# A change to a kernel

A Trainium2 kernel in Tile. Each change is traced through the code before it is run; then its result is given, and at the end why.

## The inputs

The reference program's inputs, by name, type and shape:

~~~text
x: float32 [6250, 256]
src: int32 [100000]
dst: int32 [100000]
edge_weight: float32 [100000]
L0_gnn_W0: float32 [256, 256]
L0_gnn_b0: float32 [256]
L0_gnn_g0: float32 [256]
L0_gnn_beta0: float32 [256]
L0_gnn_W1: float32 [256, 256]
L0_gnn_b1: float32 [256]
L0_gnn_g1: float32 [256]
L0_gnn_beta1: float32 [256]
L0_ffn_Wr: float32 [256, 8]
L0_ffn_br: float32 [8]
L0_ffn_ln_g: float32 [8, 256]
L0_ffn_ln_b: float32 [8, 256]
L0_ffn_W1: float32 [8, 256, 1024]
L0_ffn_b1: float32 [8, 1024]
L0_ffn_W2: float32 [8, 1024, 256]
L0_ffn_b2: float32 [8, 256]
L1_gnn_W_self: float32 [256, 256]
L1_gnn_b_self: float32 [256]
L1_gnn_W_msg: float32 [256, 256]
L1_gnn_b_msg: float32 [256]
L1_gnn_ln_gamma: float32 [256]
L1_gnn_ln_beta: float32 [256]
L1_ffn_attention_mask: float32 [8, 1, 1, 512]
L1_ffn_wr: float32 [256, 1]
L1_ffn_br: float32 [1]
L1_ffn_w1: float32 [256, 1024]
L1_ffn_b1: float32 [1024]
L1_ffn_w2: float32 [1024, 256]
L1_ffn_b2: float32 [256]
~~~

## The kernel

This version passes the check below. Parts that the changes do not touch are left out, as marked.

~~~python
from contextlib import ExitStack
import concourse.bass as bass
import concourse.tile as tile
from concourse import mybir
F32 = mybir.dt.float32
F16 = mybir.dt.float16
I32 = mybir.dt.int32
AF = mybir.ActivationFunctionType
OP = mybir.AluOpType
AX = mybir.AxisListType
PSUM = bass.MemoryType.PSUM
SYNC = mybir.DependencyInfo(mybir.DependencyClass.Sync, mybir.DependencyReason.DATA)
N = 6250
D = 256
E = 100000
P = 128
NB = 49
NPAD = NB * P
SB = 256
NI = 25
R = 18
NR = (E + R - 1) // R
JG = 7
NJG = NB // JG
IC = NI * R
SX = 16.0
SW = 64.0
EPS = 1e-5
FAR = 16384
NE = 8
HID = 1024
TB = 256
REG = NPAD + TB
NBLK = 56
ROW = 2 * D + 8
NPERM = NE * REG + TB
WC1 = 2 * 2 * HID + 24
WCOL = WC1 + 8 * 2 * D + D
C2 = (E + P - 1) // P
KK = N // 2 - 1
LEAD = 7
HOTJ = 5
REST = 42
ATB = 5
PARTS = [0], [1, 2], [3, 4, 5, 6]
PRE = -60
OT = 8
# ... lines 48 to 53 stand in the diff
def bc(ap, shape):
    return ap.to_broadcast(shape)
def bc_rows(ap, n):
    return bass.AP(tensor=ap.tensor, offset=ap.offset, ap=[[0, n], [1, ap.shape[1]]])
class K:
    def __init__(self, ctx, tc, A):
        self.ctx, self.tc, self.nc, self.A = ctx, tc, tc.nc, A
        self.ed, self.lin, self.rows = {}, {}, {}
    def pool(self, name, bufs=1, psum=False):
        if psum:
            return self.tc.tile_pool(name=name, bufs=bufs, space=PSUM)
        return self.tc.tile_pool(name=name, bufs=bufs)
    def consts(self):
        nc = self.nc
        cp = self.cp
        def iota(name, shape, pattern, base, cm, dt):
            f = cp.tile(shape, F32, name=name + "f")
            nc.gpsimd.iota(f, pattern=pattern, base=base, channel_multiplier=cm,
                           allow_small_or_imprecise_dtypes=True)
            if dt == F32:
                return f
            h = cp.tile(shape, F16, name=name)
            nc.vector.tensor_copy(h, f)
            return h
# ... lines 78 to 95 left out
    def rsqrt(self, out, var, n, eps, scale=1.0):
        nc = self.nc
        t = self.wk.tile([P, n], F32, name=f"rs{n}")
        s2 = 1.0 / (scale * scale)
        nc.vector.tensor_scalar(t, var, s2, eps * s2, op0=OP.mult, op1=OP.add)
        nc.gpsimd.tensor_tensor(out, t, self.mhalf[:, :n], op=OP.pow)
    def norm0(self, g, pool, low):
# ... lines 103 to 107 left out
        st = pool.tile([P, JG, 6], F32, name="st0")
        mv = pool.tile([P, JG, 2], F32, name="mv0")
        for c in range(JG):
            nc.vector.bn_stats(st[:, c, :], xb[:, c, :])
            yield 3
        for c in range(JG):
            nc.vector.bn_aggr(mv[:, c, :], st[:, c, :])
        yield 2
        t = pool.tile([P, JG], F32, name="t0")
        s2 = 1.0 / (SX * SX)
        nc.vector.tensor_scalar(t, mv[:, :, 1], s2, EPS * s2, op0=OP.mult, op1=OP.add)
        rs = pool.tile([P, JG], F32, name="rs0")
        yield 2
        nc.gpsimd.tensor_tensor(rs, t, self.mhalf[:, :JG], op=OP.pow)
        yield 6
        nm = pool.tile([P, JG], F32, name="nm0")
        nc.vector.scalar_tensor_tensor(nm, mv[:, :, 0], -1.0, rs, op0=OP.mult, op1=OP.mult)
        yield 2
        xf = pool.tile([P, JG, D], F32, name="xf", bufs=1)
        for c in range(JG):
            j = g * JG + c
            ap = dict(bias=nm[:, c:c + 1], scale=rs[:, c:c + 1])
            nc.scalar.activation(xf[:, c, :], xb[:, c, :], AF.Identity, **ap)
            nc.scalar.activation(self.x0hl[:, j, 0:D], xb[:, c, :], AF.Identity, **ap)
# ... lines 132 to 134 left out
    def windows(self, pool):
        nc, A = self.nc, self.A
        NH = A["heads"].shape[1]
        hi = pool.tile([P, NH], I32, name="hi")
        nc.sync.dma_start(hi, A["heads"])
        yield
        hb = pool.tile([P, NH], I32, name="hb")
        nc.vector.tensor_scalar(hb, hi, 7, None, op0=OP.arith_shift_right)
        for gs in PARTS:
# ... lines 144 to 155 left out
            idx = pool.tile([P, n], I32, name=f"idx{n}")
# ... lines 157 to 179 left out
    def edges(self, g, pool, late):
# ... lines 181 to 183 left out
        ti = pool.tile([P, JG, R], I32, name="ti")
        tj = pool.tile([P, JG, R], I32, name="tj")
# ... lines 186 to 260 left out
    def split(self, out_hi, out_lo, src, scale, tmp):
        nc = self.nc
        nc.vector.tensor_scalar(out_hi, src, scale, None, op0=OP.mult)
        nc.vector.scalar_tensor_tensor(out_lo, src, scale, out_hi, op0=OP.mult, op1=OP.subtract)
    def lin_weights(self, pool, tmp, name, scale):
# ... lines 266 to 272 left out
        self.split(h[:, :, 0, :], h[:, :, 1, :], f, scale, tmp)
    def row2(self, pool, tmp, names, scale):
# ... lines 275 to 286 left out
        self.split(hi, lo, f, scale, tmp)
# ... lines 288 to 298 left out
    def setup(self, big, tw):
# ... lines 300 to 314 left out
        for n in ("w0t", "w1t"):
            yield from self.lin_weights(big, tw, n, SW)
            yield 6
        for n, s in (("b0", SX * SW), ("b1", SX * SW), ("eb2", SW)):
            yield from self.row2(big if n != "eb2" else tw, tw, [n], s)
# ... lines 320 to 324 left out
        nc.vector.tensor_scalar(t[:, :, 10:12], t[:, :, 10:12], SX, None, op0=OP.mult)
# ... lines 326 to 348 left out
    def p4_pools(self, ctx):
        self.pa = ctx.enter_context(self.pool("pa", 2, True))
        self.p4 = ctx.enter_context(self.pool("p4", 1, True))
        self.px = ctx.enter_context(self.pool("px4", 1, True))
        self.pf = ctx.enter_context(self.pool("pf", 2, True))
        self.py = ctx.enter_context(self.pool("py", 1, True))
        self.w4 = ctx.enter_context(self.pool("w4", 1))
# ... lines 356 to 364 left out
    def build(self, i, g, d, s):
# ... lines 366 to 368 left out
        at = self.wa.tile([P, JG, SB], F16, name="at", bufs=ATB)
        for t in range(JG):
# ... lines 371 to 373 left out
            if t % 2 or t == JG - 1:
                nc.scalar.copy(at[:, t - t % 2:t + 1, 0:w], p[:, 0:t % 2 + 1, 0:w])
            if t == JG - 1:
                nc.sync.dma_start(self.AT[i, :, js, 0:w], at[:, :, 0:w])
            yield at
    def apply(self, i, j, first, last, at, xhl, extra, acc):
        nc = self.nc
        for h in range(min(2, NB - 2 * i)):
            w = at[:, j % JG, h * P:(h + 1) * P]
# ... lines 383 to 403 left out
    def linear(self, uT, W, brow):
        nc = self.nc
        ph = self.bank(1, (D,))
        nc.tensor.matmul(ph, self.ones, brow, start=True, stop=False)
        for k in range(2):
            for a, b in ((0, 0), (0, 1), (1, 0)):
                nc.tensor.matmul(ph, uT[:, a, k, :], W[:, k, b, :], start=False, stop=(k == 1 and a == 1))
        return ph
    def stats(self, ph, eps, s=""):
        nc, wp = self.nc, self.wp
        st = wp.tile([P, 6], F32, name="st" + s)
        mv = wp.tile([P, 2], F32, name="mv" + s)
        nc.vector.bn_stats(st, ph)
        nc.vector.bn_aggr(mv, st)
        t = wp.tile([P, 1], F32, name="ve" + s)
        nc.vector.tensor_scalar(t, mv[:, 1:2], eps, None, op0=OP.add)
        return t, mv
    def spread(self, todo, n, gen, slots):
        for k in slots:
            todo.setdefault(n + k, []).append(gen)
    def run_todo(self, todo, n=None):
        for m in (sorted(todo) if n is None else [n]):
            for f in todo.pop(m, []):
# ... lines 427 to 429 left out
    def graph(self, big, ewx):
        nc = self.nc
        todo = {}
# ... lines 433 to 435 left out
        self.Ew = ew.tile([P, NB, 2 * R], I32, name="Ew")
# ... lines 437 to 442 left out
        tiles = [(p, i, j) for p in range(last + 1) for i in range(NI) for j in parts[p]]
# ... lines 444 to 447 left out
        def steps(gen, k=999):
            for _ in range(k):
# ... lines 450 to 459 left out
        for _ in range(10):
# ... lines 461 to 463 left out
        for _ in self.edges(0, pool, False):
            pass
        self.at(todo, PRE + 4, win)
        self.at(todo, PRE + 5, norm)
        for t in range(JG):
            self.at(todo, PRE + 5 * t, self.bucket(0, t, pool, po, pr0, False))
        for p in range(last):
            k, m = len(PARTS[p + 1]), begin[p + 1] - begin[p]
            for q, g in enumerate(PARTS[p + 1]):
                for t in range(JG):
                    n = begin[p] + (m - REST) * (q * JG + t) // (k * JG)
                    if t == 0:
                        self.at(todo, max(n - 20, -20), self.edges(g, pool, True))
                    self.at(todo, n, self.bucket(g, t, pool, po, pr, True))
                self.at(todo, begin[p] + q * (m - 120) // k, self.norm0(g, n0, nc.gpsimd))
        for n in range(PRE, 0):
            self.tick(todo, n)
        pre.close()
        self.at(todo, 5, self.setup(big, bk.enter_context(self.pool("tw"))))
        ats = {}
        def builds():
            todo = [(i, j // JG) for p, i, j in tiles if j % JG == 0]
            hot = [self.hots(*todo.pop(0))]
            for p, i, j in tiles:
                if j % JG == 0:
                    b = self.build(i, j // JG, *hot.pop())
                if j % JG == HOTJ and todo:
                    hot.append(self.hots(*todo.pop(0)))
# ... lines 492 to 494 left out
        for _ in range(LEAD):
            next(b, None)
        for n, (p, i, j) in enumerate(tiles):
# ... lines 498 to 501 left out
            if j == parts[p][0]:
                acc = [self.pu.tile([P, D + 2], F32, name=f"acc{h}") for h in range(2)]
                for h in range(nt(i)):
                    if p < last:
                        self.at(todo, n + len(parts[p]) + 1 + 3 * h, self.partial(2 * i + h, acc[h], p))
                    else:
                        self.spread(todo, n + len(parts[p]) + 14 * h, self.post_a(2 * i + h, acc[h], True), self.SLOTS_A)
            next(b, None)
            self.apply(i, j, j == parts[p][0], j == parts[p][-1], ats[i, j // JG], self.x0hl, 1, acc)
            self.tick(todo, n)
# ... lines 512 to 514 left out
        def load(k):
            if k < NI * NJG:
                i, g = divmod(k, NJG)
                w = min(SB, NPAD - i * SB)
                at = self.wa.tile([P, JG, SB], F16, name="at", bufs=ATB)
                nc.sync.dma_start(at[:, :, 0:w], self.AT[i, :, g * JG:(g + 1) * JG, 0:w])
                ats[i, g] = at
        for k in range(ATB - 1):
            load(k)
        prep = self.prep_experts()
        for k in range(NI * NB):
            n = n0 + k
            i, j = divmod(k, NB)
            if j == 0:
                acc = [self.pu.tile([P, D + 2], F32, name=f"acc{h}") for h in range(2)]
                for h in range(nt(i)):
                    self.spread(todo, n + NB + 24 * h, self.post_b(2 * i + h, acc[h]), self.SLOTS_B)
            if j % JG == 0:
                load(k // JG + ATB - 1)
            self.apply(i, j, j == 0, j == NB - 1, ats[i, j // JG], self.x1hl, 0, acc)
            self.tick(todo, n)
            if k % 14 == 0:
                next(prep, None)
        while todo:
            n += 1
            self.tick(todo, n)
        for _ in prep:
# ... lines 542 to 547 left out
    def post_a(self, blk, acc, part=False):
# ... lines 549 to 551 left out
        if part:
            pa = [wp.tile([P, D + 1], F32, name="xr", bufs=2 * len(PARTS) - 2) for _ in PARTS[1:]]
# ... lines 554 to 573 left out
        ph = self.linear(uT, self.lin["w0t"], self.rows["b0"])
        yield
        t, mv = self.stats(ph, EPS * (SX * SW) ** 2)
        yield
        rs = wp.tile([P, 1], F32, name="rs")
        nc.gpsimd.tensor_tensor(rs, t, self.mhalf[:, :1], op=OP.pow)
        yield
        hn = wp.tile([P, D], F32, name="hn")
        nc.vector.tensor_scalar(hn, ph, mv[:, 0:1], rs, op0=OP.subtract, op1=OP.mult)
        yield
        nc.gpsimd.tensor_mul(hn, hn, self.g0)
        nc.gpsimd.tensor_add(hn, hn, self.be0)
        yield
        hh = wp.tile([P, D], F32, name="h")
        nc.scalar.activation(hh, hn, AF.Silu)
        nc.scalar.activation(self.x1hl[:, blk, 0:D], hh, AF.Copy, scale=SX)
        hs = wp.tile([P, D], F32, name="hs")
        nc.scalar.activation(hs, hh, AF.Copy, scale=SX)
        nc.gpsimd.tensor_sub(self.x1hl[:, blk, D:2 * D], hs, self.x1hl[:, blk, 0:D])
        nc.sync.dma_start(self.H1F[blk * P:(blk + 1) * P, :], hs)
    def post_b(self, blk, acc):
# ... lines 595 to 610 left out
        ph = self.linear(uT, self.lin["w1t"], self.rows["b1"])
        yield
        t, mv = self.stats(ph, EPS * (SX * SW) ** 2)
        yield
        rs = wp.tile([P, 1], F32, name="rs")
        nc.gpsimd.tensor_tensor(rs, t, self.mhalf[:, :1], op=OP.pow)
        yield
        hn = wp.tile([P, D], F32, name="hn")
        nc.vector.tensor_scalar(hn, ph, mv[:, 0:1], rs, op0=OP.subtract, op1=OP.mult)
        yield
        nc.gpsimd.tensor_mul(hn, hn, self.g1)
        nc.gpsimd.tensor_add(hn, hn, self.be1)
        yield
        hh = wp.tile([P, D], F32, name="h")
        nc.scalar.activation(hh, hn, AF.Silu)
# ... lines 626 to 630 left out
        t, mv = self.stats(x1, EPS, "b")
        yield
        rs = wp.tile([P, 1], F32, name="rsb")
        nc.gpsimd.tensor_tensor(rs, t, self.mhalf[:, :1], op=OP.pow)
        yield
        nm = wp.tile([P, 1], F32, name="nm")
        nc.vector.scalar_tensor_tensor(nm, mv[:, 0:1], -1.0, rs, op0=OP.mult, op1=OP.mult)
        xt = wp.tile([P, D], F32, name="xt")
        nc.scalar.activation(xt, x1, AF.Identity, bias=nm, scale=rs)
        yield
        t, mv = self.stats(xt, EPS, "c")
        rs = wp.tile([P, 1], F32, name="rsc")
        nc.gpsimd.tensor_tensor(rs, t, self.mhalf[:, :1], op=OP.pow)
# ... lines 644 to 648 left out
        xT = wp.tile([P, 2, P], F32, name="xT")
        nc.scalar.copy(xT, pX)
        rs2 = wp.tile([P, 1], F32, name="rs2")
        nc.vector.tensor_scalar(rs2, rs, SX, None, op0=OP.mult)
        nm = wp.tile([P, 1], F32, name="nmc")
        nc.vector.scalar_tensor_tensor(nm, mv[:, 0:1], -1.0, rs2, op0=OP.mult, op1=OP.mult)
        xn = wp.tile([P, D], F32, name="xn")
        nc.scalar.activation(xn, xt, AF.Identity, bias=nm, scale=rs2)
        yield
        pr = self.bank(2, (24,))
        for k in range(2):
            nc.tensor.matmul(pr[:, 0:8], xT[:, k, :], self.Wr[:, k, :], start=(k == 0), stop=(k == 1))
# ... lines 661 to 683 left out
        nc.scalar.activation(th, dl, AF.Tanh, scale=0.5)
# ... lines 685 to 691 left out
        pi = wp.tile([P, 2], I32, name="pi", bufs=3)
# ... lines 693 to 698 left out
        for k in range(2):
            nc.gpsimd.memset(self.spacer, 0.0)
            st = nc.gpsimd.indirect_dma_start(
                out=self.PERM, out_offset=bass.IndirectOffsetOnAxis(ap=pi[:, k:k + 1], axis=0),
                in_=rf, in_offset=None)
            if self.scat and k:
                self.tc.declare_no_dep(st.ins, self.scat[-1].ins, reason="rows of another expert")
            if len(self.scat) > 1:
                self.tc.add_manual_dep(st.ins, self.scat[-2].ins.name, SYNC, reason="one scatter at a time may be open")
            self.scat.append(st)
# ... lines 709 to 729 left out
    def block_map(self, pool, ps):
# ... lines 731 to 733 left out
        ri = pool.tile([P, 8], I32, name="rbi")
# ... lines 735 to 740 left out
        ci = pool.tile([P, 8], I32, name="ci")
# ... lines 742 to 769 left out
        self.ebi = self.cp.tile([P, NBLK], I32, name="ebi")
        nc.vector.tensor_copy(self.ebi, self.ebf)
        self.roi = self.cp.tile([P, NBLK], I32, name="roi")
        nc.vector.tensor_copy(self.roi, ro)
    def experts(self):
        nc, tc = self.nc, self.tc
        W, XR, XT, HH, IDX, WT = {}, {}, {}, {}, {}, {}
        def load(b):
            if b >= NBLK:
                return
            e = nc.sync.value_load(self.ebi[0:1, b:b + 1], min_val=0, max_val=NE - 1)
            r = nc.sync.value_load(self.roi[0:1, b:b + 1], min_val=0, max_val=NE * REG)
            XR[b] = self.wx.tile([P, 2, ROW // 2], F32, name="xrw", bufs=4)
            nc.sync.dma_start(XR[b], self.PERM[bass.ds(r, TB), :].rearrange("(m p) c -> p m c", p=P))
            for n, (o, m) in enumerate(((0, WC1), (WC1, WCOL))):
                w = self.wx.tile([P, (m - o) // 2], F32, name=f"wt{n}", bufs=3)
                W[b, n] = w.bitcast(F16)
                nc.sync.dma_start(w, self.WPK[bass.ds(e, 1), :, o // 2:m // 2].rearrange("e p c -> p (e c)"))
        def turn(b):
# ... lines 789 to 798 left out
            XT[b] = self.wx.tile([P, 2, 2, TB], F16, name="xT", bufs=2)
            gb = W[b, 0][:, 4 * HID + 16:WC1].bitcast(F32)
            xe = self.wx.tile([P, 2, TB], F32, name="xe")
            for k in range(2):
                nc.scalar.activation(xe[:, k, :], pT[:, 0, k, :], AF.Identity, bias=gb[:, 2 + k:3 + k],
                                     scale=gb[:, k:k + 1])
# ... lines 805 to 820 left out
            IDX[b] = self.wx.tile([P, 2], I32, name="ti", bufs=3)
            nc.vector.tensor_scalar(IDX[b], z, -1.0, None, op0=OP.add)
        def hidden(b):
            w = W[b, 0]
            bias = w[:, 4 * HID:WC1].bitcast(F32)
            HH[b] = self.wx.tile([P, 2, 8, TB], F16, name="hh", bufs=2)
            for c in range(0, 8, 2):
                ph = self.ph.tile([P, 2, TB], F32, name="ph")
                hf = self.wx.tile([P, 2, TB], F32, name="hf", bufs=3)
                for d in range(2):
                    n = 0
                    for k in range(2):
                        for a, q in ((0, 0), (0, 1), (1, 0)):
                            o = (k * 2 + q) * HID + (c + d) * P
                            nc.tensor.matmul(ph[:, d, :], w[:, o:o + P], XT[b][:, a, k, :], start=(n == 0), stop=(n == 5))
                            n += 1
                for d in range(2):
                    nc.scalar.activation(hf[:, d, :], ph[:, d, :], AF.Gelu, bias=bias[:, c + d:c + d + 1],
                                         scale=1.0 / (SX * SW))
# ... lines 840 to 844 left out
                py = self.py.tile([P, D], F32, name="py")
# ... lines 846 to 856 left out
        load(0)
        load(1)
        turn(0)
        prep = self.prep4()
        for b in range(NBLK + 1):
            if b < NBLK:
                load(b + 2)
# ... lines 864 to 868 left out
        for _ in prep:
            pass
    def prep4(self):
        nc, A, b4, tw = self.nc, self.A, self.b4, self.tw4
        self.srci = b4.tile([P, C2], I32, name="srci")
        nc.sync.dma_start(self.srci, A["src2"])
        yield
        di = tw.tile([P, C2], I32, name="di")
# ... lines 877 to 886 left out
        self.wrv, self.brv = self.vec(b4, "wrv"), self.vec(b4, "brv")
# ... lines 888 to 890 left out
        yield from self.row2(b4, tw, ["bself", "bmsg"], SX * SW)
        yield
        yield from self.row2(b4, tw, ["fb2"], SW)
# ... lines 894 to 915 left out
        yield from self.flag2(tw)
        self.ws = b4.tile([P, NB], F32, name="ws")
        self.mask = b4.tile([P, NB], F32, name="mask")
    def norm2(self):
        nc = self.nc
        self.wk = self.w2
        for g in range(NB // JG):
# ... lines 923 to 925 left out
            st = self.w2.tile([P, JG, 6], F32, name="st2")
            mv = self.w2.tile([P, JG, 2], F32, name="mv2")
            for c in range(JG):
                nc.vector.bn_stats(st[:, c, :], xb[:, c, :])
                nc.vector.bn_aggr(mv[:, c, :], st[:, c, :])
            rs = self.w2.tile([P, JG], F32, name="rs2")
            self.rsqrt(rs, mv[:, :, 1], JG, EPS, SX)
            nm = self.w2.tile([P, JG], F32, name="nm2")
            nc.vector.scalar_tensor_tensor(nm, mv[:, :, 0], -1.0, rs, op0=OP.mult, op1=OP.mult)
            xf = self.w2.tile([P, JG, D], F32, name="xf2", bufs=2)
            for c in range(JG):
                nc.scalar.activation(xf[:, c, :], xb[:, c, :], AF.Identity, bias=nm[:, c:c + 1], scale=rs[:, c:c + 1])
# ... lines 938 to 948 left out
    def flag2(self, pool):
# ... lines 950 to 954 left out
        for c in range(C2):
# ... lines 956 to 960 left out
            else:
                runs.append([c, c + 1, v])
# ... lines 963 to 970 left out
        nc.vector.tensor_tensor(hi, self.dstf, hi, op=OP.is_lt)
        yield
        nc.vector.tensor_mul(lo, lo, hi)
        yield
        nc.vector.tensor_scalar(hi, self.dstf, float(FAR), None, op0=OP.is_equal)
        yield
        nc.vector.tensor_add(lo, lo, hi)
        yield
        nc.vector.tensor_mul(hi, self.w8, self.w8)
        yield
        nc.vector.tensor_scalar(hi, hi, (SU * WMAX) ** 2, None, op0=OP.is_lt)
        yield
        nc.vector.tensor_mul(lo, lo, hi)
        yield
        c = pool.tile([P, 1], F32, name="fc2")
        nc.vector.tensor_reduce(c, lo, op=OP.add, axis=AX.X)
        ch = pool.tile([P, 1], F16, name="fh2")
        nc.vector.tensor_copy(ch, c)
        yield
        pf = self.pk.tile([P, 1], F32, name="pc")
        nc.tensor.matmul(pf, self.ones, ch, start=True, stop=True)
        yield
        self.fl2 = self.cp.tile([P, 1], I32, name="fl2")
# ... lines 994 to 1007 stand in the diff
            nc.vector.tensor_mul(s, s, v)
            yield 1
            nc.vector.scalar_tensor_tensor(out, s, 1.5, y, op0=OP.add, op1=OP.mult)
            yield 1
# ... lines 1012 to 1021 stand in the diff
        assert not todo or min(todo) >= n
        for gen in todo.pop(n, []):
# ... lines 1024 to 1033 stand in the diff
            G = {"g": g, "n": n, "done": 0, "b0": sum(self.GS[:g])}
            blocks += [(G, q) for q in range(n)]
        if agg is not None:
            for j, (G, q) in enumerate(blocks):
                if q == 0:
                    gen = self.group(G)
                    next(gen)
                u = self.w4.tile([P, D], F32, name="u4", bufs=2)
                nc.sync.dma_start(u, agg[j * P:(j + 1) * P, 0:D])
                nc.vector.tensor_scalar(u, u, SU, None, op0=OP.mult)
                for _ in self.post2(G, q, u):
                    pass
                if q == G["n"] - 1:
                    for _ in gen:
                        pass
            for _ in self.select(self.w4, psum, lambda: True):
                pass
            with self.pool("fs") as fs:
                for _ in self.finish(fs, lambda: True, lambda: True):
                    pass
            return
        wctx = ExitStack()
        wr = wctx.enter_context(self.pool("wr"))
        rng = [self.chunk_range(j) for j in range(NB)]
        raw, ring, todo = {}, {}, {}
        nxt = [0, 0]
        def gathers(upto):
            while nxt[0] < min(upto, C2):
                c = nxt[0]
                raw[c] = wr.tile([P, D], F32, name="raw", bufs=RAW)
                nc.gpsimd.indirect_dma_start(out=raw[c], out_offset=None, in_=self.XN2,
                                             in_offset=bass.IndirectOffsetOnAxis(ap=self.srci[:, c:c + 1], axis=0))
                nxt[0] += 1
        def weighted(upto):
            while nxt[1] < min(upto, C2):
                c = nxt[1]
                gathers(c + RAW)
                t, w, f = wr.tile([P, 2, D], F16, name="rows", bufs=RING), self.w8[:, c:c + 1], raw.pop(c)
                nc.scalar.activation(t[:, 0, :], f, AF.Copy, scale=w)
                nc.vector.scalar_tensor_tensor(t[:, 1, :], f, w, t[:, 0, :], op0=OP.mult, op1=OP.subtract)
                ring[c] = t
                nxt[1] += 1
        hot = {}
        def onehots():
            for j in range(NB):
                lo, hi = rng[j]
                dr = self.w4.tile([P, 32], F16, name="dr", bufs=3)
                nc.vector.tensor_scalar(dr[:, 0:hi - lo], self.dstf[:, lo:hi], float(-P * j), None, op0=OP.add)
                for c0 in range(lo, hi, OT):
                    T = min(OT, hi - c0)
                    d = self.w4.tile([P, P, OT], F16, name="d4", bufs=HOTS + 2)
                    nc.vector.tensor_tensor(d[:, :, 0:T], bc(dr[:, None, c0 - lo:c0 - lo + T], [P, P, T]),
                                            self.iotaO[:, :, 0:T], op=OP.is_equal)
                    hot[j, c0] = d
                    yield
        hots = onehots()
        for _ in range(HOTS):
            next(hots)
        n = 0
        weighted(rng[0][1])
        for j, (G, q) in enumerate(blocks):
            if q == 0:
                gen = self.group(G)
                next(gen)
            lo, hi = rng[j]
            nhi = rng[j + 1][1] if j + 1 < NB else C2
            pa = self.pa.tile([P, D], F32, name="pa4")
            end = n + hi - lo
            self.at(todo, n, self.post2(G, q, pa, hi - lo + 2))
            if q == G["n"] - 1:
                self.at(todo, end + 12, gen)
            for c in range(lo, hi):
                if (c - lo) % OT == 0:
                    next(hots, None)
                    d = hot.pop((j, c))
                weighted(hi + -(-(nhi - hi) * (c - lo + 1) // (hi - lo)))
                for a in range(2):
                    nc.tensor.matmul(pa, d[:, :, (c - lo) % OT], ring[c][:, a, :], start=(c == lo and a == 0),
                                     stop=(c == hi - 1 and a == 1))
                self.tick(todo, n)
                n += 1
        wctx.close()
        self.tail = True
        with self.pool("fs") as fs:
            self.at(todo, n, self.select(self.w4, psum, lambda: all(G.get("ws") for G, q in blocks)))
            self.at(todo, n, self.finish(fs, lambda: self.selected, lambda: all(G.get("y") for G, q in blocks)))
            while todo:
                self.tick(todo, n)
                n += 1
    def post2(self, G, q, agg, wait=1):
        nc, w4 = self.nc, self.w4
        j = G["b0"] + q
        xu = w4.tile([P, 2, D], F32, name="xu4", bufs=2)
        nc.sync.dma_start(xu[:, 0, :], self.XN2[j * P:(j + 1) * P, :])
        yield wait
        nc.scalar.copy(xu[:, 1, :], agg)
        yield 3
        yield from self.acquire("px")
        pT = self.px.tile([P, 4, P], F32, name="pT")
# ... lines 1133 to 1149 stand in the diff
        nc.vector.bn_aggr(G["mv"][:, q, :], G["st"][:, q, :])
        G["done"] += 1
# ... lines 1152 to 1181 stand in the diff
                nc.vector.tensor_tensor(hn[:, i], hn[:, i], bc(w[:, None, :], [P, i.stop - i.start, D]), op=op)
                yield 2
        yield 5
# ... lines 1185 to 1192 stand in the diff
        for q in range(n):
            nc.vector.bn_stats(st[:, q, :], x2[:, q, :])
            yield 1 + q % 2
        for q in range(n):
            nc.vector.bn_aggr(mv[:, q, :], st[:, q, :])
        yield 1
# ... lines 1199 to 1210 stand in the diff
            yield 1
        zh = w4.tile([P, 4, 2, D], F16, name="zh4", bufs=2)
        nc.scalar.copy(zh[:, 0:n, 0, :], zz)
        yield 2
        for i in half:
            nc.vector.tensor_tensor(zh[:, i, 1, :], z[:, i], zh[:, i, 0, :], op=OP.subtract)
            yield 2
        sc1 = w4.tile([P, D], F32, name="scr4")
        for q in range(n):
            nc.vector.scalar_tensor_tensor(sc1, z[:, q, :], 1.0 / SX, self.wrv, op0=OP.mult, op1=OP.mult,
                                           accum_out=self.ws[:, b0 + q:b0 + q + 1])
            yield 1 + q % 2
        nc.vector.tensor_scalar(self.ws[:, b0:b0 + n], self.ws[:, b0:b0 + n], self.brv[:, 0:1], None, op0=OP.add)
        wy = w4.tile([P, 4], F32, name="wy4", bufs=3)
        nc.vector.tensor_scalar(wy[:, 0:n], self.ws[:, b0:b0 + n], 1.0 / SW, None, op0=OP.mult)
        G["ws"] = True
        nc.vector.tensor_scalar(rs[:, 0:n], rs[:, 0:n], 1.0 / SX, 1.0, op0=OP.mult, op1=OP.add)
        nc.vector.tensor_scalar(nm[:, 0:n], nm[:, 0:n], 1.0 / SX, None, op0=OP.mult)
        yield 6
        for q in range(n):
            nc.scalar.activation(hn[:, q, :], x2[:, q, :], AF.Identity, bias=nm[:, q:q + 1], scale=rs[:, q:q + 1])
            yield 1
        nc.sync.dma_start(self.BASE[b0 * P:(b0 + n) * P, :].rearrange("(c p) f -> p c f", p=P), h)
        self.locks.remove("chain")
        zT = w4.tile([P, 2, 2, 4 * P], F16, name="zT4")
        yield from self.acquire("ffn")
        for q in range(0, n, 2):
            m = min(2, n - q)
            yield from self.acquire("px")
            pT = self.px.tile([P, 4, P], F32, name="pT").rearrange("p a b -> p (a b)").bitcast(F16)
            pT = pT.rearrange("p (a k c) -> p a k c", a=2, k=2)
            for e in range(m):
                for a in range(2):
                    for k in range(2):
                        nc.tensor.transpose(pT[:, a, k, e * P:(e + 1) * P], zh[:, q + e, a, k * P:(k + 1) * P], self.ident)
            yield 2
            nc.scalar.copy(zT[:, :, :, q * P:(q + m) * P], pT[:, :, :, 0:m * P])
            self.locks.remove("px")
            yield 1
        N4 = n * P
        hh = w4.tile([P, 2, 8, 4 * P], F16, name="hh4")
        pf, hf = {}, {}
        for c in range(10):
            if c < 8:
                pf[c] = self.pf.tile([P, 4 * P], F32, name="pf4")
                m = 0
                for k in range(2):
                    for a, b in ((0, 0), (0, 1), (1, 0)):
                        nc.tensor.matmul(pf[c][:, 0:N4], self.F1[:, k, b, c * P:(c + 1) * P], zT[:, a, k, 0:N4],
                                         start=(m == 0), stop=(m == 5))
                        m += 1
                        if m == 3:
                            yield self.pace(2)
            if c >= 2:
                nc.vector.tensor_sub(hh[:, 1, c - 2, 0:N4], hf[c - 2][:, 0:N4], hh[:, 0, c - 2, 0:N4])
            if 1 <= c < 9:
                hf[c - 1] = w4.tile([P, 4 * P], F32, name="hf4", bufs=2)
                act = dict(bias=self.fb1[:, c - 1:c], scale=1.0 / sc)
                nc.scalar.activation(hf[c - 1][:, 0:N4], pf[c - 1][:, 0:N4], AF.Gelu_apprx_tanh, **act)
                nc.scalar.activation(hh[:, 0, c - 1, 0:N4], pf[c - 1][:, 0:N4], AF.Gelu_apprx_tanh, **act)
            yield self.pace(1)
        yield self.pace(2)
        for q in range(n):
            py = self.py.tile([P, D], F32, name="py4")
            nc.tensor.matmul(py, self.ones, self.rows["fb2"], start=True, stop=False)
            for c in range(8):
                for a, b in ((0, 0), (0, 1), (1, 0)):
                    nc.tensor.matmul(py, hh[:, a, c, q * P:(q + 1) * P], self.F2[:, c, b, :], start=False,
                                     stop=(c == 7 and a == 1))
                if c % 2:
                    yield self.pace(2)
            y = w4.tile([P, D], F32, name="yw4", bufs=2)
            nc.scalar.activation(y, py, AF.Copy, scale=wy[:, q:q + 1])
            nc.sync.dma_start(self.YW[(b0 + q) * P:(b0 + q + 1) * P, :], y)
        self.locks.remove("ffn")
        G["y"] = True
    def select(self, pool, psum, ready):
        nc = self.nc
        big = -3.0e38
        shl = pool.tile([P, 8, 15], I32, name="shl")
        i16 = pool.tile([P, 15], I32, name="si16")
        nc.gpsimd.iota(i16, pattern=[[1, 15]], base=1, channel_multiplier=0)
        for r in range(8):
            nc.vector.tensor_scalar(shl[:, r, :], i16, 28 - 4 * r, None, op0=OP.logical_shift_left)
        def to_float(bits, key, n):
            s = pool.tile([P, n], I32, name=f"sb{n}")
            nc.vector.tensor_scalar(s, key, 31, -1, op0=OP.arith_shift_right, op1=OP.bitwise_xor)
            nc.vector.tensor_scalar(s, s, -2 ** 31, None, op0=OP.bitwise_or)
            nc.vector.tensor_tensor(bits, s, key, op=OP.bitwise_xor)
        th0 = pool.tile([P, 15], I32, name="sth0")
        to_float(th0, shl[:, 0, :], 15)
        one = pool.tile([P, NB], F32, name="sone")
        nc.vector.memset(one, 1.0)
        v = pool.tile([P, 1], F32, name="sv")
        nc.vector.tensor_scalar(v, self.pidx, float(N - (NB - 1) * P), None, op0=OP.is_lt)
        nb = pool.tile([P, 1], F32, name="snb")
        nc.vector.tensor_scalar(nb, v, -big, big, op0=OP.mult, op1=OP.add)
        while not ready():
            yield 1
        self.tail = False
# ... lines 1311 to 1314 left out
        kb = pool.tile([P, 1], I32, name="skb")
        full = [P, 15, NB]
        for r in range(8):
# ... lines 1318 to 1320 left out
            else:
                th = pool.tile([P, 15], I32, name="sth")
# ... lines 1323 to 1333 left out
            mi = pool.tile([P, 1], I32, name="smi")
# ... lines 1335 to 1340 left out
            yield TAIL[1]
# ... lines 1342 to 1345 left out
        nc.vector.tensor_scalar(eq, w, t, None, op0=OP.is_equal)
        c1 = pool.tile([P, 1], F32, name="sc1")
        nc.vector.tensor_reduce(c1, gt, op=OP.add, axis=AX.X)
        c2 = pool.tile([P, 1], F16, name="sc2")
        nc.vector.tensor_copy(c2, c1)
        pc = psum()
        nc.tensor.matmul(pc[:, 63:64], self.ones, c2, start=True, stop=True)
        need = pool.tile([P, 1], F32, name="sneed")
        nc.vector.tensor_scalar(need, pc[:, 63:64], -1.0, float(KK), op0=OP.mult, op1=OP.add)
        pe = psum()
        nc.tensor.matmul(pe[:, 0:NB], self.ones, eq, start=True, stop=True)
        inc = pool.tile([P, NB], F32, name="sinc")
        nc.vector.tensor_tensor_scan(inc, one, pe[:, 0:NB], 0.0, OP.mult, OP.add)
        nc.vector.tensor_tensor(inc, inc, pe[:, 0:NB], op=OP.subtract)
        pr = psum()
        nc.tensor.matmul(pr[:, 0:NB], self.stri, eq, start=True, stop=True)
        nc.vector.tensor_tensor(inc, inc, pr[:, 0:NB], op=OP.add)
        ok = pool.tile([P, NB], F32, name="sok2")
        nc.vector.tensor_scalar(ok, inc, need, None, op0=OP.is_lt)
        nc.vector.tensor_mul(ok, ok, eq)
        nc.vector.tensor_add(self.mask, gt, ok)
        self.selected = True
    def finish(self, pool, ready, done):
        nc, out = self.nc, self.A["out"]
# ... lines 1370 to 1378 stand in the diff
            yield 12
            load(g)
# ... lines 1381 to 1389 stand in the diff
                nc.scalar.activation(yw[:, c, :], yw[:, c, :], AF.Copy, scale=m[:, c:c + 1])
            nc.gpsimd.tensor_scalar(yw[:, 3, :], yw[:, 3, :], m[:, 3:4], None, op0=OP.mult)
            nc.gpsimd.tensor_tensor(bs[:, 3, :], yw[:, 3, :], bs[:, 3, :], op=OP.add)
            for c in range(4, JG):
                nc.vector.scalar_tensor_tensor(bs[:, c, :], yw[:, c, :], m[:, c:c + 1], bs[:, c, :], op0=OP.mult, op1=OP.add)
            nc.vector.tensor_tensor(bs[:, 0:3, :], yw[:, 0:3, :], bs[:, 0:3, :], op=OP.add)
            n = min(N - g * JG * P, JG * P)
            q = n // P
            r0 = g * JG * P
            nc.sync.dma_start(out[r0:r0 + q * P, :].rearrange("(c p) f -> p c f", p=P), bs[:, 0:q, :])
            if n % P:
                nc.sync.dma_start(out[r0 + q * P:r0 + n, :], bs[0:n % P, q, :])
            yield 1
    def slow_agg(self, row, col, table, weighted):
        nc, tc = self.nc, self.tc
        with self.pool("sl", 1) as q, self.pool("slp", 1, True) as ps:
            z = q.tile([P, 10, 260], F32, name="z")
            nc.vector.memset(z, 0.0)
            for c in range(5):
                nc.sync.dma_start(self.AGG[c * 10 * P:(c + 1) * 10 * P, :].rearrange("(c p) f -> p c f", p=P), z)
            trash = q.tile([P, 1], F32, name="trash")
            nc.vector.tensor_scalar(trash, self.pidx, float(NPAD), None, op0=OP.add)
            with tc.For_i(0, C2 * P, P) as e:
                ri = q.tile([P, 1], I32, name="ri")
                ci = q.tile([P, 1], I32, name="ci")
                nc.sync.dma_start(ri, self.A[row][bass.ds(e, P), :])
                nc.sync.dma_start(ci, self.A[col][bass.ds(e, P), :])
                g = q.tile([P, 260], F32, name="g")
                nc.vector.memset(g, 1.0)
                off = bass.IndirectOffsetOnAxis(ap=ci[:, 0:1], axis=0)
                nc.gpsimd.indirect_dma_start(out=g[:, 0:D], out_offset=None, in_=table, in_offset=off)
                if weighted:
                    w = q.tile([P, 1], F32, name="w")
                    nc.sync.dma_start(w, self.A["wf"][bass.ds(e, P), :])
                    nc.vector.tensor_scalar(g[:, 0:D], g[:, 0:D], w[:, 0:1], None, op0=OP.mult)
                cur = q.tile([P, 260], F32, name="cur")
                nc.gpsimd.indirect_dma_start(out=cur, out_offset=None, in_=self.AGG,
                                             in_offset=bass.IndirectOffsetOnAxis(ap=ri[:, 0:1], axis=0))
                rf = q.tile([P, 1], F32, name="rf")
                nc.vector.tensor_copy(rf, ri)
# ... lines 1430 to 1443 left out
                oi = q.tile([P, 1], I32, name="oi")
# ... lines 1445 to 1447 left out
    def slow_posts(self, post):
        for b in range(NB):
            acc = self.wp.tile([P, D + 1], F32, name="sacc")
            self.nc.sync.dma_start(acc, self.AGG[b * P:(b + 1) * P, 0:D + 1])
            for _ in post(b, acc):
                pass
def body(tc, A):
    with ExitStack() as ctx:
# ... lines 1456 to 1470 left out
        with ExitStack() as c1:
# ... lines 1472 to 1477 left out
            k.fl1 = cp.tile([P, 1], I32, name="fl1")
# ... lines 1479 to 1503 left out
        with ExitStack() as c1:
            b4 = k.b4 = c1.enter_context(k.pool("b4"))
            with ExitStack() as c2:
# ... lines 1507 to 1512 left out
                k.ph = c2.enter_context(k.pool("phx", 4, True))
# ... lines 1514 to 1530 left out
def layout(inputs):
# ... lines 1532 to 1540 left out
    tail = np.concatenate([np.zeros((P, R), src.dtype), np.full((P, R), FAR, dst.dtype)], 1)
    a["win"] = np.concatenate([win, tail], 0)
# ... lines 1543 to 1565 left out
    a["wrv"], a["brv"] = np.ascontiguousarray(g("L1_ffn_wr").T), g("L1_ffn_br")[None]
# ... lines 1567 to 1570 left out
def kernel(**inputs):
    import numpy as _np
    import concourse.bacc as _bacc
    from concourse.bass_utils import run_bass_kernel_spmd as _run
# ... lines 1575 to 1585 left out
~~~

## The check

Each version is built for the chip and then run in the instruction-level simulator with its race detector on. The run must end, and the outputs must be finite and agree with the reference within bounds. A version can fail by a data race, a semaphore race, a deadlock, NaN or inf, wrong values, a read of memory that it has not written, or a refusal by the build. The simulator fills memory that was never written with NaN and refuses most reads of bytes that still belong to an earlier tile. Tile gives a tile its slot at its first write; tiles of one tag take their slots in the order in which the code first writes them, while other ready work may be reordered; a deadlock over slots is found when the kernel is built.

## Change 1, to the kernel above

~~~diff
--- before.py
+++ after.py
@@ -48,6 +48,7 @@
 RING = 56
 RAW = 16
 TAIL = 2, 8
+PH = 2
 HOTS = 2
 SU = 8.0
 WMAX = 30.0
@@ -994,14 +995,14 @@
         nc.vector.tensor_scalar(self.fl2, pf, float(C2 * P), None, op0=OP.is_equal)
     def rsq(self, out, v, n):
         nc = self.nc
-        i = self.w4.tile([P, n], I32, name=f"rqi{n}")
+        i = self.w4.tile([P, n], I32, name=f"rqi{n}", bufs=2)
         nc.vector.tensor_scalar(i, v.bitcast(I32), 1, None, op0=OP.arith_shift_right)
         yield 1
         nc.vector.tensor_scalar(i, i, -1.0, float(0x5F3759DF), op0=OP.mult, op1=OP.add)
         nc.vector.tensor_scalar(v, v, -0.5, None, op0=OP.mult)
         yield 1
         y = i.bitcast(F32)
-        s = self.w4.tile([P, n], F32, name=f"rqs{n}")
+        s = self.w4.tile([P, n], F32, name=f"rqs{n}", bufs=2)
         for _ in range(3):
             nc.vector.tensor_mul(s, y, y)
             yield 1
@@ -1012,10 +1013,10 @@
             y = out
     def pace(self, d):
         return d * (TAIL[0] if self.tail else 1)
-    def acquire(self, name):
-        while name in self.locks:
+    def acquire(self, name, n=1):
+        while self.locks.count(name) >= n:
             yield 1
-        self.locks.add(name)
+        self.locks.append(name)
     def at(self, todo, n, gen):
         todo.setdefault(n, []).append(gen)
     def tick(self, todo, n):
@@ -1024,10 +1025,10 @@
             d = next(gen, None)
             if d:
                 self.at(todo, n + d, gen)
-    GS = [4] * 11 + [3, 2]
+    GS = [4] * 11 + [4, 1]
     def part4(self, agg=None):
         nc = self.nc
-        self.locks, self.ph_owner, self.tail, self.selected = set(), None, False, False
+        self.locks, self.tail, self.selected = [], False, False
         psum = lambda: self.pa.tile([P, D], F32, name="pa4")[:, 0:64]
         blocks = []
         for g, n in enumerate(self.GS):
@@ -1133,17 +1134,21 @@
         for k in range(4):
             nc.tensor.transpose(pT[:, k, :], xu[:, k // 2, k % 2 * P:k % 2 * P + P], self.identf)
         yield 3
+        yield from self.acquire("xT", 2)
         xT = w4.tile([P, 4, P], F32, name="xT4", bufs=2)
         nc.scalar.copy(xT, pT)
         self.locks.remove("px")
         yield 4
-        while self.ph_owner not in (None, G["g"]):
+        if q % 2 == 0:
+            yield from self.acquire("ph", PH)
+            G["ph"].append(self.p4.tile([P, 2, D], F32, name="ph4", bufs=PH))
+        while len(G["ph"]) <= q // 2:
             yield 1
-        self.ph_owner = G["g"]
-        ph = G["ph"][:, q, :]
+        ph = G["ph"][q // 2][:, q % 2, :]
         nc.tensor.matmul(ph, self.ones, self.rows["bself"], start=True, stop=False, skip_group_check=True)
         for k in range(4):
             nc.tensor.matmul(ph, xT[:, k, :], self.Wsm[:, k, :], start=False, stop=(k == 3), skip_group_check=True)
+        self.locks.remove("xT")
         yield 5
         nc.vector.bn_stats(G["st"][:, q, :], ph)
         yield 2
@@ -1152,30 +1157,32 @@
     def group(self, G):
         nc, w4 = self.nc, self.w4
         n, b0 = G["n"], G["b0"]
-        G["ph"] = self.p4.tile([P, 4, D], F32, name="ph4")
-        G["st"] = w4.tile([P, 4, 6], F32, name="st4")
-        G["mv"] = w4.tile([P, 4, 2], F32, name="mv4")
+        G["ph"] = []
+        G["st"] = w4.tile([P, 4, 6], F32, name="st4", bufs=3)
+        G["mv"] = w4.tile([P, 4, 2], F32, name="mv4", bufs=3)
         yield
         half = [slice(q, min(q + 2, n)) for q in range(0, n, 2)]
         sc = SX * SW
         while G["done"] < n:
             yield 1
-        yield from self.acquire("chain")
-        x2 = w4.tile([P, 4, D], F32, name="x2g")
+        yield from self.acquire("chain", 2)
+        x2 = w4.tile([P, 4, D], F32, name="x2g", bufs=2)
         nc.sync.dma_start(x2[:, 0:n, :], self.X1F[b0 * P:(b0 + n) * P, :].rearrange("(c p) f -> p c f", p=P))
-        v = w4.tile([P, 4], F32, name="v4")
+        v = w4.tile([P, 4], F32, name="v4", bufs=2)
         nc.vector.tensor_scalar(v[:, 0:n], G["mv"][:, 0:n, 1], EPS * sc * sc, None, op0=OP.add)
         yield 1
-        rs = w4.tile([P, 4], F32, name="r4")
+        rs = w4.tile([P, 4], F32, name="r4", bufs=2)
         yield from self.rsq(rs[:, 0:n], v[:, 0:n], n)
-        nm = w4.tile([P, 4], F32, name="nm4")
+        nm = w4.tile([P, 4], F32, name="nm4", bufs=2)
         nc.vector.scalar_tensor_tensor(nm[:, 0:n], G["mv"][:, 0:n, 0], -1.0, rs[:, 0:n], op0=OP.mult, op1=OP.mult)
         yield 2
-        hn = w4.tile([P, 4, D], F32, name="hn4")
+        hn = w4.tile([P, 4, D], F32, name="hn4", bufs=2)
         for q in range(n):
-            nc.scalar.activation(hn[:, q, :], G["ph"][:, q, :], AF.Identity, bias=nm[:, q:q + 1], scale=rs[:, q:q + 1])
+            nc.scalar.activation(hn[:, q, :], G["ph"][q // 2][:, q % 2, :], AF.Identity, bias=nm[:, q:q + 1],
+                                 scale=rs[:, q:q + 1])
+            if q % 2 or q == n - 1:
+                self.locks.remove("ph")
             yield 1
-        self.ph_owner = None
         yield 1
         for i in half:
             for w, op in ((self.gam, OP.mult), (self.bet, OP.add)):
@@ -1185,8 +1192,8 @@
         h = hn[:, 0:n, :]
         nc.scalar.activation(h, h, AF.Gelu)
         yield 4
-        st = w4.tile([P, 4, 6], F32, name="st5")
-        mv = w4.tile([P, 4, 2], F32, name="mv5")
+        st = w4.tile([P, 4, 6], F32, name="st5", bufs=2)
+        mv = w4.tile([P, 4, 2], F32, name="mv5", bufs=2)
         for i in half:
             nc.vector.tensor_tensor(x2[:, i], x2[:, i], hn[:, i], op=OP.add)
             yield 2
@@ -1199,12 +1206,12 @@
         s2 = 1.0 / (SX * SX)
         nc.vector.tensor_scalar(v[:, 0:n], mv[:, 0:n, 1], s2, EPS * s2, op0=OP.mult, op1=OP.add)
         yield 1
-        rs = w4.tile([P, 4], F32, name="r5")
+        rs = w4.tile([P, 4], F32, name="r5", bufs=2)
         yield from self.rsq(rs[:, 0:n], v[:, 0:n], n)
-        nm = w4.tile([P, 4], F32, name="nm5")
+        nm = w4.tile([P, 4], F32, name="nm5", bufs=2)
         nc.vector.scalar_tensor_tensor(nm[:, 0:n], mv[:, 0:n, 0], -1.0, rs[:, 0:n], op0=OP.mult, op1=OP.mult)
         yield 10
-        z = w4.tile([P, 4, D], F32, name="z4")
+        z = w4.tile([P, 4, D], F32, name="z4", bufs=2)
         zz = z[:, 0:n, :]
         for q in range(n):
             nc.scalar.activation(z[:, q, :], x2[:, q, :], AF.Identity, bias=nm[:, q:q + 1], scale=rs[:, q:q + 1])
@@ -1370,9 +1377,9 @@
         t = {}
         def load(g):
             rows = slice(g * JG * P, (g + 1) * JG * P)
-            bs = pool.tile([P, JG, D], F32, name=f"bs{g}")
+            bs = pool.tile([P, JG, D], F32, name=f"bs{g % (NJG - 1)}")
             nc.sync.dma_start(bs, self.BASE[rows, :].rearrange("(c p) f -> p c f", p=P))
-            yw = pool.tile([P, JG, D], F32, name=f"yw{g}")
+            yw = pool.tile([P, JG, D], F32, name=f"yw{g % (NJG - 1)}")
             nc.sync.dma_start(yw, self.YW[rows, :].rearrange("(c p) f -> p c f", p=P))
             t[g] = bs, yw
         for g in range(NJG - 2):
@@ -1381,9 +1388,8 @@
         while not (ready() and done()):
             yield 1
         for g in range(NJG):
-            if g == 0:
-                load(NJG - 2)
-                load(NJG - 1)
+            if g < 2:
+                load(NJG - 2 + g)
             bs, yw = t[g]
             m = self.mask[:, g * JG:(g + 1) * JG]
             for c in range(3):
~~~

### Trace

**1. Hunks in order.**
- Constant `PH = 2` is added.
- `rsq`: tags `rqi{n}` and `rqs{n}` go to 2 slots.
- `acquire` takes a count. `locks` becomes a list.
- `GS` ends `[4, 1]` instead of `[3, 2]`. `ph_owner` is removed.
- `post2`: new lock `xT` (2). `ph4` changes from one `[P, 4, D]` tile per group to `[P, 2, D]` per pair of blocks, 2 slots, lock `ph` (2).
- `group`: `chain` admits 2. `st4`, `mv4` get 3 slots. `x2g`, `v4`, `r4`, `nm4`, `hn4`, `st5`, `mv5`, `r5`, `nm5`, `z4` get 2.
- `finish`: `bs` and `yw` use 6 tags for 7 loads. `load(6)` moves to trip 1.

**2. PSUM space and banks.** `[P, 2, D]` in F32 is 2048 bytes, one bank; two slots are two banks, as the old 4096-byte tile was. With `pa` 2, `px` 1, `pf` 2 and `py` 1 the sum is 8. The slice `[:, q % 2, :]` is 1 KiB inside one bank.

**3. Accumulation bits.** Can block q=1 wipe block q=0's partial sum? Its `start=True` clears the bits of the whole bank, as the Trainium skill's PSUM page says, but not the data. All five matmuls of a block are written with no yield between them, so q=0's sum is complete in program order before q=1's start. Bank-level dependencies within the tile keep `bn_stats` apart from the next block's matmuls.

**4. SBUF.** The large growth is `x2g`, `hn4`, `z4`: 3 × 4096 = 12288 bytes. Small tiles, padded to 32 bytes: `st4` 192, `mv4` 64, `st5` 96, `mv5` 32, five `[P, 4]` tags 160, and the `rq` tags go from 6 tiles to 8, 64 more. That is 608, so 12896. The `fs` pool loses two tiles of 7 × 256 × 4 = 7168 bytes, 14336. The tail phase shrinks by 1440 bytes. The main phase has `wr` instead: 16 + 56 slots of 1 KiB = 72 KiB, against 12 × 7168 = 84 KiB of `fs`, so the tail still dominates.

**5. Group sizes.** 11·4 + 4 + 1 = 49 = NB. For n=1, `half` is `[slice(0, 1)]`, `N4` is 128, and the transposes run with m=1. `q == n - 1` releases `ph` at q=0. For n=4, removals occur at q=1 and q=3, matching two acquires. Every new key is set before it is read: `G["ph"] = []` runs at the first `next(gen)`, before that block's `post2`.

**6. Can the locks close a cycle?** `px` may be held while waiting for `xT`, `xT` while waiting for `ph`, and `ph` waits for a group to enter `chain` and run its activations. That part of the chain takes neither `px` nor `ffn`, and `chain` is removed before `acquire("ffn")`. The remaining danger is group g+1 taking a `ph` slot before group g's q=2. Call E the end of a group's last block. Its `post2` wakes at E+2, transposes at E+5, copies at E+8, takes `ph` at E+12 and is done at E+19. The group passes `chain` at about E+20, `rsq` costs 11, and activations start near E+34, so `ph` is released near E+35 and E+37. The next group's q=0 wants it near E+29, waits a few ticks and gets it; q=2 comes two blocks, about 34 ticks, later. No overtaking arises.

**7. `xT4` and `xu4`.** `xT` is removed after the reading matmuls, so a third `xT4` is never written before the first one's readers. `xu4` has 2 slots: block j's last read is near its end +5, and block j+2's DMA starts a block length after that end. The wait in step 6 does not hold `px` across this span.

**8. Chain tiles.** All 2-slot tags are used between `acquire("chain", 2)` and `remove("chain")`; the final activation into `hn` and the BASE DMA precede the remove. `mv4` is last read before `ph` is released, so at most two groups hold unread statistics, against 3 slots.

**9. Do `zh4` (2) and `wy4` (3), left unchanged, suffice now that two chains overlap?** Both outlive `chain`. Counting yields for n=4: `zh` is written near E+93, `wy` near E+105, `ffn` wanted near E+115. The ffn body is 6 + 26 + 2 + 32 = 66 ticks. If a block is about 17 chunks with its shared boundary, a group period is about 68 and the backlog stays small. A middle group therefore has at most two `zh` live.

**10. The tail, where `pace` doubles.** Let T be the last block's end, that block being about 14 chunks. On that period, E is T−150, T−82 and T−14 for groups 9, 10, 11. Group 9 enters ffn near T−35 and, doubled after T, ends near T+60. Group 10 writes `zh` near T+11 and transposes it by about T+66. Group 11 writes `zh` near T+79. Group 12 is done near T+28, enters `chain` near T+33 when group 10 leaves, and with n=1 writes `zh` near T+89. Groups 11 and 12 then fill two slots, group 10's having been read. `wy` is live for 10, 11 and 12: exactly three, group 9's last read being near T+60. The margins are about 13 and 30 ticks. Even with a slip, the blocked write would wait on transposes that need nothing from it, and other ready work can be placed first.

**11. `finish`.** Loads 0..4 are made early; load 4 reads blocks 28..34, in groups 7 and 8, whose YW writes end near T−37. `load(5)` comes in trip 0 into `bs5`. `load(6)` comes in trip 1 into `bs0`, `yw0`, after trip 0's computations and output DMA are written, so the slot release covers them. Trip 5 and trip 6 read `t[5]` and `t[6]`, both set. DRAM rows 5 and 6 are loaded after `ready() and done()`.

**12. `agg` path.** It runs each `post2` to its end, so q=0 and q=2 acquire two `ph` and the group generator then releases both before the next group. The counts return to zero.

**13. Weighing.** No certain fault was found. The riskiest access is group 12's `zh4` write beside group 11's, closed by group 10's transposes being written first; unseen chunk ranges could narrow that margin. `load(6)` reusing `bs0` is closed by its place in trip 1. The forecast is a pass, with a slot deadlock as the main residual risk.

Verdict before the run: it passes the check (chance of passing: 80 in 100).

### Result

The version deadlocked.

~~~text
DeadlockException: Deadlock detected!
Tile scr4_57511 (needed by I-57512, InstTensorScalarPtr from kernel.py::1227) is waiting for a slot of tag 'scr4' (without tag= or offset=, a tile's tag is its name) of pool 'w4' (bufs=1); all of that tag's slots are held by scr4_57507.
If the tiles on a line above must be live at the same time, raise bufs= for their tag or give some of them another tag.
  line 1588, in kernel: with tile.TileContext(nc) as tc:
~~~

## Trying a fix

The write I-57512 of `scr4_57511` (line 1227) waits for the only `scr4` slot, held by `scr4_57507`. `group` makes `sc1` once, then writes it n times with yields between, so the tile spans ticks. `acquire("chain", 2)` let two groups run there; `scr4` kept one slot. Counted from entering `chain`, four blocks write at 79, 80, 82, 83, one block at 60. On step 10's times, group 11 ends at T+89 and group 12 writes at T+93; a few ticks' slip in the chunk ranges likely puts 12's write among 11's, whose remaining writes the release needs. A repair can keep the slot free across yields. A second slot would serve; one tile per `q` needs no space. Other one-slot tiles, `zT4` and `hh4`, are first written under `ffn`.

~~~diff
--- before.py
+++ after.py
@@ -1223,6 +1223,6 @@
             nc.vector.tensor_tensor(zh[:, i, 1, :], z[:, i], zh[:, i, 0, :], op=OP.subtract)
             yield 2
-        sc1 = w4.tile([P, D], F32, name="scr4")
         for q in range(n):
+            sc1 = w4.tile([P, D], F32, name="scr4")
             nc.vector.scalar_tensor_tensor(sc1, z[:, q, :], 1.0 / SX, self.wrv, op0=OP.mult, op1=OP.mult,
                                            accum_out=self.ws[:, b0 + q:b0 + q + 1])
~~~

Each scratch tile now has one instruction, written before any yield, so its release never needs a later write of another group. Space and values are unchanged, as nothing reads the scratch. Group 12 may now leave `chain` before group 11 and reach `ffn` first; `zT4` is still first written under that lock, and `wy4` has three slots. A `zh4` or `wy4` deadlock hidden by the first is the remaining risk, judged small. Chance of passing: 86 in 100.

The patched version passed the check.

The run confirms that one `scr4` tile per `q` removes the wait, and that no later slot fault was hidden. It does not show which groups met or at which ticks, and it was not run on a chip. The patch cures the fault and gives up no part of the change: two groups may still share `chain`. A second slot for `scr4`, 1024 bytes more, was another place to mend. No run tested that.

## Why change 1 failed

The deciding rule comes from the code and the message: a tile keeps its slot until its last access, so tiles live at the same time need a slot each. Before the change, `acquire("chain")` let one group at a time into this stretch, and one `scr4` slot was enough.

The message names neither group, nor what keeps the holder's later writes from going first. The new `GS` only shifts the timing; the second place in `chain` opens the overlap.

On a chip. The build stops while the instructions are being ordered, so no program exists and nothing reaches a chip.

The trace in hindsight. Step 8 was incomplete. It checked "All 2-slot tags are used between" the chain lock's ends, and step 9 added `zh4` and `wy4`. No step asked which tags in that stretch still had one slot, and `name="scr4"` has no `bufs`.

By step 10's own estimates, four ticks was the whole margin between the two groups' writes. It rested on a guessed period of 68; if groups 10 and 11 end more than about 72 ticks apart, the writes can interleave. A longer period does not move group 12's write far ahead of group 11's: group 12 is done only near T+28 by step 10, so it writes near T+88 at the earliest. The exact chunk ranges are not printed, but the unguarded overlap is.

Step 10's "Even with a slip" was also unsupported: being able to go first was asserted for `zh4`, not shown. Its margin of about 13 ticks was miscounted too: with two slots group 11 need not wait for group 10, and group 12's write near T+89 stands about 23 ticks after group 10's transposes near T+66. The patched version leaves `zh4` at two slots and passes, so that tag was not a second fault. Step 13 named a slot deadlock as the residual risk, but tied it to the wrong tag.

To carry over. When a lock's count goes from one to two, list every tile tag used while it is held, including those the diff leaves alone. For each tag with one slot whose accesses span a yield, check whether the second holder can first write it before the first holder's last access, above all where group sizes differ.
